# A change to a kernel

A Trainium2 kernel in raw Bass. Each change is traced through the code before it is run; then its result is given, and at the end why.

## The inputs

From the reference program:

~~~python
kernel_name = 'mk_gps_d1_gnn_r8_3be802'
~~~

The reference program's inputs, by name, type and shape:

~~~text
x: float32 [1250, 1024]
src: int32 [41250]
dst: int32 [41250]
L0_gnn_rms_w: float32 [1024]
L0_gnn_W_down: float32 [1024, 256]
L0_gnn_Wl: float32 [256, 256]
L0_gnn_Wr: float32 [256, 256]
L0_gnn_att: float32 [4, 64]
L0_gnn_W_up: float32 [256, 1024]
L0_mix_W_q: float32 [1024, 1024]
L0_mix_W_k: float32 [1024, 1024]
L0_mix_W_v: float32 [1024, 1024]
L0_ffn_gate_w: float32 [2, 1024]
L0_ffn_w1: float32 [2, 1024, 512]
L0_ffn_b1: float32 [2, 512]
L0_ffn_w2: float32 [2, 512, 1024]
L0_ffn_b2: float32 [2, 1024]
L0_ffn_sw1: float32 [1024, 512]
L0_ffn_sb1: float32 [512]
L0_ffn_sw2: float32 [512, 1024]
L0_ffn_sb2: float32 [1024]
~~~

## The kernel

This version passes the check below. Parts that the changes do not touch are left out, as marked.

~~~python
import numpy as np
import concourse.bass as bass
from concourse import mybir
from contextlib import ExitStack
f32, i32, bf16 = mybir.dt.float32, mybir.dt.int32, mybir.dt.bfloat16
ALU = mybir.AluOpType
ACT = mybir.ActivationFunctionType
AXX = mybir.AxisListType.X
N, D, HID, H, E = 1250, 1024, 256, 4, 41250
DH = HID // H
PR, T = 125, 10
NB, BR = 5, 250
KD = D // 128
G = 10
BLOCKS = E // G
EP = E // PR
QC = -(-(BLOCKS + N) // 128)
SLOTS = QC + T - 1
ROW = 125
ROWS = E // ROW
FH = 512
XLW, XRW = HID + H, HID + 2 * H
ACT_J = 9
RING = 4
BIG = 1.0e30
RNE = 12582912.0
NEG_SLOPE = 0.2
assert E == BLOCKS * G == PR * EP == ROWS * ROW and EP % G == 0 and QC == NB * KD + 2
class Steps:
    def __init__(self, eng, sem):
        self.eng, self.sem, self.done, self.turn = eng, sem, 0, 0
    def add(self, ins):
        ins.then_inc(self.sem, 1)
        self.done += 1
    def wait(self):
        self.eng.wait_ge(self.sem, self.turn + self.done)
    def link(self, ins):
        self.add(ins)
        self.wait()
    def enter(self, i, per):
        self.start, self.per, self.done = self.done, per, 0
        self.turn = i * per + self.start
    def leave(self, times):
        assert self.done == self.per, (self.done, self.per)
        self.done, self.turn = self.start + times * self.per, 0
def gps_layer(nc, x, src, dst, rms_w, W_down, Wl, Wr, att, W_up, W_q, W_k, W_v,
              gate_w, w1, b1, w2, b2, sw1, sb1, sw2, sb2, out):
    dram = lambda name, shape, dt=f32: nc.dram_tensor(name, shape, dt, kind="Internal").ap()
# ... lines 49 to 52 left out
    q_d = dram("q_d", (NB, 128, KD * BR))
# ... lines 54 to 57 left out
    with ExitStack() as ctx:
        sb = lambda name, shape, dt=f32: ctx.enter_context(nc.sbuf_tensor(name, shape, dt))
        sem = lambda name: ctx.enter_context(nc.semaphore(name))
        WT = sb("WT", [128, 3 * KD * D])
        arena = sb("arena", [128, RING * G * XLW + G * HID])
        blk = sb("blk", [128, 6500])
        wraw = sb("wraw", [128, 2, D])
        wt = WT[:, :].rearrange("p (w k e) -> p w k e", w=3, k=KD)
        w1s = WT[:, 0:3 * 4096].rearrange("p (e k h) -> p e k h", e=3, k=KD)
        w2s = WT[:, 3 * 4096:6 * 4096].rearrange("p (e k d) -> p e k d", e=3, k=4)
        def third(a, n):
            return WT[:, 2 * KD * D + a:2 * KD * D + a + n]
# ... lines 70 to 80 left out
        def second(a, n):
            return WT[:, KD * D + a:KD * D + a + n]
# ... lines 83 to 87 left out
        shiftA, shiftB, before = (second(7632 + PR * i, PR)[0:PR] for i in range(3))
# ... lines 89 to 92 left out
        XL = arena[:, 0:RING * G * XLW].rearrange("p (r j w) -> p r j w", r=RING, j=G)
        msg = arena[:, RING * G * XLW:].rearrange("p (j f) -> p j f", j=G)
        XB = blk[:, 0:2000].rearrange("p (k r) -> p k r", k=KD)
        KVb = blk[:, 2000:4000].rearrange("p (k r) -> p k r", k=KD)
        Qb = blk[:, 4000:6000].rearrange("p (k r) -> p k r", k=KD)
        RH = arena[:, 0:QC * 265].rearrange("p (q w) -> p q w", q=QC)
        acc = blk[0:PR, 0:T * 265].rearrange("p (t w) -> p t w", t=T)
        RH_END = QC * 265
        def lane(a, *shape):
            n = int(np.prod(shape))
            v = arena[:, RH_END + a:RH_END + a + n]
            return v.rearrange("p (j w) -> p j w", w=shape[1]) if len(shape) == 2 else v
        ML = lane(0, QC, H)
        NL = lane(168, QC)
        PF = lane(210, QC + 1)
        FW = lane(254, QC, H)
        BW = lane(422, QC, H)
        FL = lane(590, QC, 9)
        FG = lane(968, QC, 9)
        ends = lane(1346, 4, H)
        edge_pen = lane(1362, 2, QC)
        carry = lane(1446, 3, H)
        XL2 = blk[0:PR, 2650:2650 + T * XLW].rearrange("p (t w) -> p t w", t=T)
        iota_n = blk[:, 5250:5250 + N]
        x1T = arena[:, 0:2000].rearrange("p (k r) -> p k r", k=KD)
        x2T = arena[:, 2000:4000].rearrange("p (k r) -> p k r", k=KD)
        sqT = arena[:, 4000:6000].rearrange("p (k r) -> p k r", k=KD)
        yT = sqT
        hT = arena[:, 6000:9000].rearrange("p (j r) -> p j r", j=12)
        gT = arena[:, 9000:9000 + 2 * N].rearrange("p (k r) -> p k r", k=2)
        xrow = blk[0:PR, 0:2 * D].rearrange("p (k d) -> p k d", k=2)
        qT = blk[:, 2048:4048].rearrange("p (k r) -> p k r", k=KD)
        yrow = blk[0:PR, 4096:4096 + 2 * D].rearrange("p (k d) -> p k d", k=2)
        diff = sb("diff", [128, 128])
        ident = sb("ident", [128, 128])
        ones = sb("ones", [128, 128])
# ... lines 129 to 149 left out
        TAB = sb("TAB", [128, KD, 2 * G], i32)
        XR = sb("XR", [128, RING, XRW])
# ... lines 152 to 157 left out
        MR = sb("MR", [128, QC, H])
        DN = sb("DN", [128, QC, H])
        avg = sb("avg", [128, 128])
        eps = sb("eps", [128, 1])
        gw = sb("gw", [128, KD, 2])
        gwd = sb("gwd", [128, KD])
        b1s = sb("b1s", [128, 12])
        b2s = sb("b2s", [128, 3, KD])
        vb = sb("vb", [128, 2, BR])
        sq = sb("sq", [128, 2, 2 * BR])
        laneT = sq[:, :, :].rearrange("p a b -> p (a b)")[0:H, 0:774].rearrange("p (a l) -> p a l", a=6)
        msk = sq[:, 0, :].rearrange("p (e r) -> p e r", e=2)
        gwb = arena[:, 11500:11500 + KD * 128].rearrange("p (k m) -> p k m", k=KD)
        hot = vb[:, :, :].rearrange("p a b -> p (a b)")[:, 0:3 * PR].rearrange("p (k n) -> p k n", k=3)
        nrm = sb("nrm", [128, 2 * BR])
        gacc = sb("gacc", [128, KD])
        gpart = sb("gpart", [128, KD])
        ps = [ctx.enter_context(nc.psum_tensor(f"ps{i}", [128, 512], f32)) for i in range(8)]
        consts = sem("consts"); dv = sem("dv"); av = sem("av"); pl = sem("pl"); passed = sem("passed")
        ld_small = sem("ld_small"); ld_edges = sem("ld_edges"); ld_x = sem("ld_x"); ld_wd = sem("ld_wd")
        tab_ready = sem("tab_ready"); tab_stored = sem("tab_stored")
# ... lines 179 to 184 left out
        xT_stored = sem("xT_stored"); hT_pe = sem("hT_pe"); hT_act = sem("hT_act"); lr_pe = sem("lr_pe")
        lr_dve = sem("lr_dve"); tabs_ready = sem("tabs_ready"); tabs_stored = sem("tabs_stored")
        w_ld = [sem("w_ld0"), sem("w_ld1")]
        w_pe = sem("w_pe"); w_act = sem("w_act")
# ... lines 189 to 191 left out
        o_stored = [sem("o_stored0"), sem("o_stored1")]
        xb_here = sem("xb_here"); kvq_pe = sem("kvq_pe"); sq_act = sem("sq_act")
        kv_dve = sem("kv_dve"); sq_pe = sem("sq_pe"); norm_act = sem("norm_act")
        block_dve = sem("block_dve"); q_stored = sem("q_stored")
# ... lines 196 to 200 left out
        hot_ready = sem("hot_ready"); slot_pe = sem("slot_pe"); slot_dve = sem("slot_dve")
        self_ready = sem("self_ready"); self_act = sem("self_act"); gnn_ready = sem("gnn_ready")
        gT_pe = sem("gT_pe"); gT_dve = sem("gT_dve")
        ff_w = sem("ff_w"); ff_small = sem("ff_small"); gate_ready = sem("gate_ready")
        xq_here = sem("xq_here"); x1_pe = sem("x1_pe"); x1_dve = sem("x1_dve"); mean_pe = sem("mean_pe")
        cen_dve = sem("cen_dve"); sqr_act = sem("sqr_act"); var_pe = sem("var_pe"); dev_act = sem("dev_act")
        x2_dve = sem("x2_dve"); gate_pe = sem("gate_pe"); mask_dve = sem("mask_dve"); h_pe = sem("h_pe")
        h_dve = sem("h_dve"); h_act = sem("h_act"); y_pe = sem("y_pe"); y_dve = sem("y_dve")
        yT_pe = sem("yT_pe"); yr_act = sem("yr_act"); yr_dve = sem("yr_dve"); out_stored = sem("out_stored")
        block = ctx.enter_context(nc.Block())
        def alone(eng, s, value):
            eng.wait_ge(s, value)
            eng.sem_inc(passed)
        @block.sync
        def _(sp):
            for s in (xT_stored, q_stored, out_stored, *o_stored):
                sp.sem_inc(s)
            sp.dma_start(heads_i, dst[::ROW].rearrange("(a r) -> a r", a=1), allow_slow_non_contiguous=True).then_inc(ld_edges, 16)
            sp.dma_start(src_sb, src.rearrange("(p e) -> p e", p=PR)).then_inc(ld_edges, 16)
            sp.dma_start(dst_sb, dst.rearrange("(p e) -> p e", p=PR)).then_inc(ld_edges, 16)
            sp.dma_start(x_all, x.rearrange("(t p) d -> p t d", p=PR)).then_inc(ld_x, 16)
            sp.dma_start(att8[:, :], att.rearrange("h d -> (h d)").partition_broadcast(128)).then_inc(ld_small, 16)
            sp.dma_start(rmsw[:, :], rms_w.rearrange("(k p) -> p k", p=128), allow_slow_non_contiguous=True).then_inc(ld_small, 16)
            sp.dma_start(gw[:, :, 0], gate_w[0].rearrange("(k p) -> p k", p=128), allow_slow_non_contiguous=True).then_inc(ff_small, 16)
            sp.dma_start(gw[:, :, 1], gate_w[1].rearrange("(k p) -> p k", p=128), allow_slow_non_contiguous=True).then_inc(ff_small, 16)
            for e, (a, c) in enumerate(((b1[0], b2[0]), (b1[1], b2[1]), (sb1, sb2))):
                sp.dma_start(b1s[:, 4 * e:4 * e + 4], a.rearrange("(k p) -> p k", p=128), allow_slow_non_contiguous=True).then_inc(ff_small, 16)
                sp.dma_start(b2s[:, e], c.rearrange("(k p) -> p k", p=128), allow_slow_non_contiguous=True).then_inc(ff_small, 16)
            sp.dma_start(wd, W_down.rearrange("(k p) h -> p k h", p=128)).then_inc(ld_wd, 16)
            sp.dma_start(wl, Wl.rearrange("(k p) h -> p k h", p=128)).then_inc(ld_wd, 16)
# ... lines 231 to 233 left out
            sp.wait_ge(index_ready, 1)
            sp.dma_start(n_d.rearrange("(q p) a -> p (q a)", p=128), ngf[:, :], allow_slow_non_contiguous=True).then_inc(nodes_stored, 16)
            with sp.Fori(0, NB) as b:
                sp.wait_ge(xT_act, 1 + 2 * b + 2)
                sp.wait_ge(xT_dve, 1 + 2 * b + 2)
                sp.dma_start(xnT_d[bass.ds(b, 1)].rearrange("a p f -> (a p) f"),
                             xnTb.rearrange("p k r -> p (k r)")).then_inc(xT_stored, 16)
            sp.wait_ge(tabs_ready, 1)
            sp.dma_start(xl_tab.rearrange("(t p) w -> p t w", p=PR), XLs).then_inc(tabs_stored, 16)
            sp.dma_start(xr_tab.rearrange("(t p) w -> p t w", p=PR), XRs).then_inc(tabs_stored, 16)
            sp.wait_ge(xT_pe, 1 + 4 * NB)
            for w, W in enumerate((W_k, W_q, W_v)):
                with sp.Fori(0, KD // 2) as i:
# ... lines 247 to 253 left out
            def load_x(b):
                sp.dma_start(XB.rearrange("p k r -> p (k r)"),
                             xnT_d[bass.ds(b, 1)].rearrange("a p f -> (a p) f")).then_inc(xb_here, 16)
            def store_chunk(q, e):
                alone(sp, sums, RING + q + 1)
                sp.dma_start(o_d[bass.ds(q, 1)].rearrange("a p f -> (a p) f"), oo[:, e % 2, :]).then_inc(o_stored[e % 2], 16)
                sp.dma_start(m_d[bass.ds(q * 128, 128), :],
                             MR[:, bass.ds(q, 1), :].rearrange("p a h -> p (a h)")).then_inc(stats_stored, 16)
            def edge_block(b, more):
                for e in range(KD):
                    store_chunk(KD * b + e, e)
                    if e == KD - 2 and more:
                        alone(sp, kvq_pe, 1 + KD * b + KD)
                        load_x(b + 1)
                alone(sp, block_dve, 1 + b + 1)
                sp.dma_start(q_d[bass.ds(b, 1)].rearrange("a p f -> (a p) f"),
                             Qb.rearrange("p k r -> p (k r)")).then_inc(q_stored, 16)
            load_x(0)
            with sp.Fori(0, NB - 1) as b:
                edge_block(b, True)
            edge_block(NB - 1, False)
            for q in range(NB * KD, QC):
                store_chunk(q, q)
            sp.wait_ge(kvq_pe, 1 + NB * KD)
            for e, (a, c) in enumerate(((w1[0], w2[0]), (w1[1], w2[1]), (sw1, sw2))):
                sp.dma_start(w1s[:, e], a.rearrange("(k p) h -> p k h", p=128)).then_inc(ff_w, 16)
                sp.dma_start(w2s[:, e], c.rearrange("(k p) d -> p k d", p=128)).then_inc(ff_w, 16)
            sp.dma_start(wraw[:, :, :], W_up.rearrange("(k p) d -> p k d", p=128)).then_inc(ff_w, 16)
            sp.wait_ge(stats_stored, 16 * QC)
            sp.wait_ge(nodes_stored, 16)
            sp.dma_start(ML, m_d.rearrange("(l j) h -> l j h", j=QC)).then_inc(lanes_here, 16)
            sp.dma_start(NL, n_d.rearrange("(l j) a -> l (j a)", j=QC)).then_inc(lanes_here, 16)
            sp.wait_ge(o_stored[0], 1 + 16 * (QC // 2))
            sp.wait_ge(o_stored[1], 1 + 16 * (QC // 2))
            sp.dma_start(RH[:, :, 0:HID], o_d.rearrange("q p f -> p q f")).then_inc(o_here, 16)
            sp.wait_ge(q_stored, 1 + 16 * NB)
            sp.dma_start(XL2, xl_tab.rearrange("(t p) w -> p t w", p=PR)).then_inc(xl2_here, 16)
            sp.wait_ge(factors_ready, 1)
            sp.dma_start(f_d.rearrange("(l j) w -> l j w", j=QC), FL).then_inc(factors_stored, 16)
            sp.wait_ge(factors_stored, 16)
            sp.dma_start(FG, f_d.rearrange("(q p) w -> p q w", p=128)).then_inc(factors_here, 16)
            sp.wait_ge(gT_pe, NB)
            with sp.Fori(0, NB) as b:
                alone(sp, x1_dve, 1 + KD * b)
                sp.dma_start(xrow, x[bass.ds(b * BR, BR), :].rearrange("(k p) d -> p k d", p=PR)).then_inc(xq_here, 16)
                sp.dma_start(qT.rearrange("p k r -> p (k r)"),
                             q_d[bass.ds(b, 1)].rearrange("a p f -> (a p) f")).then_inc(xq_here, 16)
                alone(sp, yr_act, 1 + 2 * b + 2)
                alone(sp, yr_dve, 1 + 2 * b + 2)
                sp.dma_start(out[bass.ds(b * BR, BR), :].rearrange("(k p) d -> p k d", p=PR), yrow).then_inc(out_stored, 16)
            sp.wait_ge(out_stored, 1 + 16 * NB)
        @block.gpsimd
        def _(pool):
            g = nc.gpsimd
            at = Steps(pool, pl)
            g.memset(bidx[:, QC:], 0)
            g.memset(eps[:, :], 1e-5).then_inc(consts, 1)
            g.iota(diff[:, :], pattern=[[1, 128]], base=0, channel_multiplier=-1, allow_small_or_imprecise_dtypes=True).then_inc(consts, 1)
            g.iota(cols[:, :], pattern=[[1, 128]], base=0, channel_multiplier=0, allow_small_or_imprecise_dtypes=True).then_inc(consts, 1)
            g.iota(gid[:, :], pattern=[[128, QC]], base=0, channel_multiplier=1, allow_small_or_imprecise_dtypes=True).then_inc(consts, 1)
            g.iota(nid[:, :], pattern=[[PR, T]], base=0, channel_multiplier=1, allow_small_or_imprecise_dtypes=True).then_inc(consts, 1)
            pool.wait_ge(rows_wanted, 1)
            for t in range(T):
                g.indirect_dma_start(row_i[:, t, :], None, dst.rearrange("(r w) -> r w", w=ROW),
                                     bass.IndirectOffsetOnAxis(ridx[:, t:t + 1], 0)).then_inc(rows_here, 16)
            pool.wait_ge(index_ready, 1)
            pool.wait_ge(tab_stored, 16)
            pool.wait_ge(tabs_stored, 32)
            at.link(g.tensor_copy(bcol[:, 0:1], bidx[:, 0:1]))
            g.indirect_dma_start(TAB[:, 0, :], None, edge_tab[:, :],
                                 bass.IndirectOffsetOnAxis(bcol[:, 0:1], 0)).then_inc(tab_here[0], 16)
            def gather(q, e, uses, last=False):
                r, nxt = e % RING, (e + 1) % KD
                alone(pool, sums, RING + q + 1 - RING)
                if not last:
                    at.add(g.tensor_copy(bcol[:, nxt:nxt + 1], bidx[:, bass.ds(q + 1, 1)]))
                at.add(g.tensor_copy(ncol[:, r:r + 1], nidx[:, bass.ds(q, 1)]))
                alone(pool, pl, at.turn + at.done)
                if not last:
                    g.indirect_dma_start(TAB[:, nxt, :], None, edge_tab[:, :],
                                         bass.IndirectOffsetOnAxis(bcol[:, nxt:nxt + 1], 0)).then_inc(tab_here[nxt], 16)
                alone(pool, tab_here[e], 16 * uses)
                g.indirect_dma_start(XR[:, r, :], None, xr_tab[:, :],
                                     bass.IndirectOffsetOnAxis(ncol[:, r:r + 1], 0)).then_inc(xl_here[r], 16)
                for j in range(G):
                    g.indirect_dma_start(XL[:, r, j, :], None, xl_tab[:, :],
                                         bass.IndirectOffsetOnAxis(TAB[:, e, j:j + 1], 0)).then_inc(xl_here[r], 16)
            with pool.Fori(0, NB) as b:
                at.enter(b, 2 * KD)
                for e in range(KD):
                    gather(KD * b + e, e, b + 1)
            at.leave(NB)
            gather(NB * KD, 0, NB + 1)
            gather(NB * KD + 1, 1, NB + 1, last=True)
            pool.wait_ge(block_dve, 1 + NB)
            pool.wait_ge(q_stored, 1 + 16 * NB)
            g.iota(iota_n, pattern=[[1, N]], base=0, channel_multiplier=0, allow_small_or_imprecise_dtypes=True).then_inc(consts, 1)
        @block.scalar
        def _(act):
# ... lines 353 to 367 left out
            for w in range(3):
# ... lines 369 to 374 left out
                with act.Fori(0, KD // 2) as i:
                    for k in range(2):
# ... lines 377 to 380 left out
                        last.then_inc(w_act, 1)
            def weigh(q, e):
                r = e % RING
                act.wait_ge(scores, q + 1)
                a.activation(sc[:, r], sc[:, r], ACT.Exp).then_inc(exps, 1)
                act.wait_ge(exps, q + 1)
                for j in range(ACT_J):
                    for h in range(H):
                        m = XL[:, r, j, h * DH:h * DH + DH]
                        last = a.mul(m, m, sc[:, r, j, h:h + 1])
                last.then_inc(mul_act, 1)
            weigh(0, 0)
            weigh(1, 1)
            with act.Fori(0, NB) as b:
                for e in range(KD):
# ... lines 396 to 399 left out
                    if e >= 2:
                        alone(act, kv_dve, 1 + u - 1)
                        alone(act, sq_pe, u - 1)
                    act.wait_ge(kvq_pe, 1 + u + 1)
                    a.copy(vb[:, k, :], ps[2 + k][:, 0:BR])
                    a.copy(Qb[:, e, :], ps[k][:, BR:2 * BR])
                    a.activation(sq[:, k, :], ps[k][:, 0:2 * BR], ACT.Square).then_inc(sq_act, 1)
                    if e == KD - 1:
                        act.wait_ge(sq_pe, KD * b + KD)
                        a.activation(nrm[:, :], ps[4][:, 0:2 * BR], ACT.Sqrt).then_inc(norm_act, 1)
                    weigh(u + 2, e + 2)
            act.wait_ge(shift_ready, 1)
            a.activation(FL[:, :, 0:H], FL[:, :, 0:H], ACT.Exp).then_inc(factor_act, 1)
            act.wait_ge(self_ready, 1)
            a.activation(es[:, 0], es[:, 0], ACT.Exp).then_inc(self_act, 1)
            act.wait_ge(ff_small, 16 * 8)
            with act.Fori(0, NB) as b:
                alone(act, yT_pe, 1 + 4 * b)
                act.wait_ge(cen_dve, b + 1)
                a.activation(sqT, x2T, ACT.Square).then_inc(sqr_act, 1)
                alone(act, x2_dve, 1 + b)
                act.wait_ge(var_pe, b + 1)
                a.activation(nrm[:, 0:BR], ps[3][:, 0:BR], ACT.Sqrt, bias=eps[:, :]).then_inc(dev_act, 1)
                for j in range(12):
                    if j < 8:
                        act.wait_ge(h_dve, 8 * b + j + 1)
                        a.activation(hT[:, j], hT[:, j], ACT.Relu, bias=b1s[:, j:j + 1]).then_inc(h_act, 1)
                    else:
                        act.wait_ge(h_pe, 12 * b + j + 1)
                        a.activation(hT[:, j], ps[j % 2][:, 0:BR], ACT.Relu, bias=b1s[:, j:j + 1]).then_inc(h_act, 1)
                alone(act, out_stored, 1 + 16 * b)
                for k in range(2):
                    act.wait_ge(yT_pe, 1 + 4 * b + 2 * k + 1)
                    a.copy(yrow[:, k, 0:512], ps[4 + 2 * k][0:PR, :]).then_inc(yr_act, 1)
        @block.vector
        def _(dve):
            for s in (x1_dve, block_dve, x2_dve, xT_dve, lr_dve, kv_dve, slot_dve, y_dve, mask_dve, yr_dve, *([sums] * RING)):
                dve.sem_inc(s)
            v = nc.vector
            at = Steps(dve, dv)
            bc = lambda ap, shape: ap.to_broadcast(shape)
            TT, TS, STT, RED = v.tensor_tensor, v.tensor_scalar, v.scalar_tensor_tensor, v.tensor_reduce
# ... lines 442 to 463 left out
            at.link(RED(ix[:, 0, 0:T], cmp1[:, :, 0:ROW], AXX, ALU.add))
            STT(ix[:, 2, 0:T], ix[:, 1, 0:T], float(ROW), ix[:, 0, 0:T], ALU.mult, ALU.add).then_inc(first_edges, 1)
            dve.wait_ge(first_edges, 1)
            first = ix[:, 2, 0:T]
            def floor_div(to, a, d, margin, w):
                at.link(TS(ix[:, w, 0:T], a, 1.0 / d, -margin, ALU.mult, ALU.add))
                at.link(TS(to, ix[:, w, 0:T], RNE, -RNE, ALU.add, ALU.add))
# ... lines 471 to 670 left out
            with dve.Fori(0, SLOTS // 3) as i:
# ... lines 672 to 679 left out
                for k in range(3):
# ... lines 681 to 683 left out
                    alone(dve, slot_dve, 1 + s)
                    dve.wait_ge(slot_pe, 1 + s + 1)
                    TT(at_t, at_t, ps[k][0:PR, 0:265], ALU.add).then_inc(slot_dve, 1)
            dve.wait_ge(slot_dve, 1 + SLOTS)
            has = acc[:, :, 264:265]
            wide = lambda ap: ap.to_broadcast([PR, T, H])
            at.link(TS(es[:, 1, :, 0:1], has, -1.0, 1.0, ALU.mult, ALU.add))
            at.link(TT(es[:, 0], esel[:, :, :], wide(es[:, 1, :, 0:1]), ALU.mult))
            at.link(TT(es[:, 1], es[:, 0], acc[:, :, HID + H:HID + 2 * H], ALU.add))
            TT(es[:, 0], esel[:, :, :], es[:, 1], ALU.subtract).then_inc(self_ready, 1)
            dve.wait_ge(self_act, 1)
            dve.wait_ge(xl2_here, 16)
# ... lines 696 to 704 left out
            for b in range(NB):
                dve.wait_ge(gT_pe, b + 1)
                v.tensor_copy(gT[:, :, b * BR:b * BR + BR], ps[3 + b % 2][:, 0:2 * BR].rearrange("p (k r) -> p k r", k=2)).then_inc(gT_dve, 1)
            dve.wait_ge(ff_small, 16 * 8)
            TT(gwd[:, :], gw[:, :, 1], gw[:, :, 0], ALU.subtract)
            TT(b2s[:, 0], b2s[:, 0], b2s[:, 1], ALU.add)
            dve.wait_ge(ld_small, 32)
            at.link(v.memset(msk[:, :, :], 0.0))
            at.link(TT(b2s[:, 0], b2s[:, 0], b2s[:, 2], ALU.add))
            v.tensor_copy(gwb[:, :, :], gwd[:, :, None].to_broadcast([128, KD, 128])).then_inc(gate_ready, 1)
            with dve.Fori(0, NB) as b:
                at.enter(b, 1)
                alone(dve, y_dve, 1 + KD * b)
                for e in range(KD):
                    dve.wait_ge(x1_pe, KD * b + e + 1)
                    STT(x1T[:, e], qT[:, e], gacc[:, e:e + 1], ps[e % 2][:, 0:BR], ALU.mult, ALU.add).then_inc(x1_dve, 1)
                dve.wait_ge(mean_pe, b + 1)
                TT(x2T, x1T, ps[2][:, None, 0:BR].to_broadcast([128, KD, BR]), ALU.subtract).then_inc(cen_dve, 1)
                dve.wait_ge(dev_act, b + 1)
                at.link(v.reciprocal(nrm[:, 0:BR], nrm[:, 0:BR]))
                TT(x2T, x2T, nrm[:, None, 0:BR].to_broadcast([128, KD, BR]), ALU.mult).then_inc(x2_dve, 1)
                dve.wait_ge(gate_pe, b + 1)
                TS(msk[:, 0, :], ps[2][:, 0:BR], 0.0, None, ALU.is_le)
                TS(msk[:, 1, :], ps[2][:, 0:BR], 0.0, None, ALU.is_gt).then_inc(mask_dve, 1)
                alone(dve, mask_dve, 1 + b + 1)
                for j in range(8):
                    dve.wait_ge(h_pe, 12 * b + j + 1)
                    TT(hT[:, j], ps[j % 2][:, 0:BR], msk[:, j // 4, :], ALU.mult).then_inc(h_dve, 1)
                for e in range(KD):
                    dve.wait_ge(y_pe, KD * b + e + 1)
                    STT(yT[:, e], ps[e % 2][:, 0:BR], b2s[:, 0, e:e + 1], x1T[:, e], ALU.add, ALU.add).then_inc(y_dve, 1)
                alone(dve, out_stored, 1 + 16 * b)
                for k in range(2):
                    dve.wait_ge(yT_pe, 1 + 4 * b + 2 * k + 2)
                    v.tensor_copy(yrow[:, k, 512:], ps[5 + 2 * k][0:PR, :]).then_inc(yr_dve, 1)
        @block.tensor
        def _(pe):
            for s in (w_pe, kvq_pe, hT_pe, lr_pe, yT_pe, xT_pe, slot_pe):
                pe.sem_inc(s)
            mm = nc.tensor.matmul
            def chain(out_ap, pairs, start=True, stop=True):
                for n, (l, r) in enumerate(pairs):
                    last = mm(out_ap, l, r, start=start and n == 0, stop=stop and n == len(pairs) - 1)
                return last
            pe.wait_ge(dv, 1)
            pe.wait_ge(heads_f, 1)
            mm(ps[7][:, 0:ROWS], ones[0:1, :], heads[0:1], start=True, stop=True).then_inc(heads_bc, 1)
            pe.wait_ge(first_edges, 1)
            chain(ps[6][0:PR, 0:T], [(shiftA, ix[:, 2, 0:T]), (shiftB, ix[:, 2, 1:T + 1])]).then_inc(next_edges, 1)
            pe.wait_ge(unaligned, 1)
            mm(ps[5][0:PR, 0:T], before, ix[:, 7, 0:T], start=True, stop=True)
            mm(ps[5][0:PR, 16:16 + T], ones[0:PR, 0:PR], ix[:, 7, 0:T], start=True, stop=True).then_inc(unaligned_sums, 1)
            pe.wait_ge(hits, 1)
            chain(ps[4][:, 0:2 * QC], [p for t in range(T) for p in
                  ((stepR[:, t, :], hitA[:, t, :]), (onesb[:, :], hitB[:, t, :]))]).then_inc(group_counts, 1)
            pe.wait_ge(wd_ready, 1)
            with pe.Fori(0, NB) as b:
                for k in range(2):
                    for h in range(2):
# ... lines 764 to 767 left out
                        for c in range(4):
                            last = nc.tensor.transpose(ps[2 * k + h][:, c * PR:c * PR + PR],
                                                       wraw[0:PR, k, (4 * h + c) * 128:(4 * h + c) * 128 + 128], ident[0:PR, 0:PR])
                        last.then_inc(xT_pe, 1)
                alone(pe, xT_act, 1 + 2 * b + 2)
                alone(pe, xT_dve, 1 + 2 * b + 2)
# ... lines 774 to 793 left out
            with pe.Fori(0, NB) as b:
                alone(pe, xb_here, 16 * (b + 1))
                for e in range(KD):
# ... lines 797 to 800 left out
                    for w, to in ((0, ps[k][:, 0:BR]), (1, ps[k][:, BR:2 * BR]), (2, ps[2 + k][:, 0:BR])):
                        last = chain(to, [(wt[:, w, c, e * 128:e * 128 + 128], XB[:, c, :]) for c in range(KD)])
                    last.then_inc(kvq_pe, 1)
                    for s in ([e - 1] if e else []) + ([e] if e == KD - 1 else []):
                        alone(pe, sq_act, 1 + KD * b + s + 1)
# ... lines 806 to 818 left out
            with pe.Fori(0, SLOTS // 3) as i:
                for k in range(3):
# ... lines 821 to 823 left out
                    alone(pe, hot_ready, s + 1)
                    mm(ps[k][0:PR, 0:265], hot[:, k, :], RH[:, bass.ds(qq, 1), :].rearrange("p a w -> p (a w)"), start=True, stop=True).then_inc(slot_pe, 1)
            pe.wait_ge(gnn_ready, 1)
            for b in range(NB):
                if b >= 2:
                    pe.wait_ge(gT_dve, b - 1)
                for h in range(2):
                    for k in range(2):
                        last = nc.tensor.transpose(ps[3 + b % 2][:, h * BR + k * PR:h * BR + k * PR + PR],
                                                   acc[:, 2 * b + k, h * 128:h * 128 + 128], ident[0:PR, 0:PR])
                last.then_inc(gT_pe, 1)
            pe.wait_ge(gT_dve, NB)
            pe.wait_ge(ff_w, 16 * 7)
            pe.wait_ge(gate_ready, 1)
            with pe.Fori(0, NB) as b:
                alone(pe, xq_here, 32 * (b + 1))
                alone(pe, y_dve, 1 + KD * b)
                for e in range(KD):
                    if e >= 2:
                        alone(pe, x1_dve, 1 + KD * b + e - 1)
                    to = ps[e % 2]
                    cut = slice(e * 128, e * 128 + 128)
                    mm(to[:, 0:PR], xrow[:, 0, cut], ident[0:PR, 0:PR], start=True, stop=False)
                    mm(to[:, PR:BR], xrow[:, 1, cut], ident[0:PR, 0:PR], start=False, stop=False)
                    chain(to[:, 0:BR], [(wraw[:, k, cut], gT[:, k, bass.ds(b * BR, BR)]) for k in range(2)], start=False).then_inc(x1_pe, 1)
                alone(pe, x1_dve, 1 + KD * b + KD)
                alone(pe, mask_dve, 1 + b)
                chain(ps[2][:, 0:BR], [(avg[:, :], x1T[:, k]) for k in range(KD)]).then_inc(mean_pe, 1)
                alone(pe, sqr_act, b + 1)
                chain(ps[3][:, 0:BR], [(avg[:, :], sqT[:, k]) for k in range(KD)]).then_inc(var_pe, 1)
                alone(pe, x2_dve, 1 + b + 1)
                chain(ps[2][:, 0:BR], [(gwb[:, k, :], x2T[:, k]) for k in range(KD)]).then_inc(gate_pe, 1)
                for j in range(12):
                    x, c = j // 4, (j % 4) * 128
                    if 2 <= j < 10:
                        alone(pe, h_dve, 8 * b + j - 1)
                    elif j >= 10:
                        alone(pe, h_act, 12 * b + j - 1)
                    chain(ps[j % 2][:, 0:BR], [(w1s[:, x, k, c:c + 128], x2T[:, k]) for k in range(KD)]).then_inc(h_pe, 1)
                alone(pe, h_act, 12 * b + 12)
                for e in range(KD):
                    if e >= 2:
                        alone(pe, y_dve, 1 + KD * b + e - 1)
                    chain(ps[e % 2][:, 0:BR], [(w2s[:, j // 4, j % 4, e * 128:e * 128 + 128], hT[:, j]) for j in range(12)]).then_inc(y_pe, 1)
                alone(pe, y_dve, 1 + KD * b + KD)
                alone(pe, yr_act, 1 + 2 * b)
                alone(pe, yr_dve, 1 + 2 * b)
                for k in range(2):
                    for h in range(2):
                        for c in range(4):
                            last = nc.tensor.transpose(ps[4 + 2 * k + h][0:PR, c * 128:c * 128 + 128],
                                                       yT[:, 4 * h + c, k * PR:k * PR + PR], ident[:, :])
                        last.then_inc(yT_pe, 1)
_INS = ["x", "src", "dst", "L0_gnn_rms_w", "L0_gnn_W_down", "L0_gnn_Wl", "L0_gnn_Wr", "L0_gnn_att", "L0_gnn_W_up",
        "L0_mix_W_q", "L0_mix_W_k", "L0_mix_W_v", "L0_ffn_gate_w", "L0_ffn_w1", "L0_ffn_b1", "L0_ffn_w2",
        "L0_ffn_b2", "L0_ffn_sw1", "L0_ffn_sb1", "L0_ffn_sw2", "L0_ffn_sb2"]
def kernel(**inputs):
# ... lines 881 to 886 left out
    for name in _INS:
        a = _np.ascontiguousarray(inputs[name])
        arrays[f"in_{name}_dram"] = a
        args.append(nc.dram_tensor(f"in_{name}_dram", a.shape, _mybir.dt.from_np(a.dtype), kind="ExternalInput").ap())
    args.append(nc.dram_tensor("out_0_dram", (1250, 1024), _mybir.dt.float32, kind="ExternalOutput").ap())
# ... lines 892 to 895 left out
~~~

## The check

Each version is built for the chip and then run in the instruction-level simulator with its race detector on. The run must end, and the outputs must be finite and agree with the reference within bounds. A version can fail by a data race, a semaphore race, a deadlock, NaN or inf, wrong values, a read of memory that it has not written, or a refusal by the build. The simulator fills memory that was never written with NaN and refuses most reads of bytes that still belong to an earlier tile. The race detector takes semaphore waits and drains, with what follows from them, as order. Queue order serves between TensorE's matmuls and transposes, except in the row-tile case below; on another engine it does not order a compute instruction's write after an earlier compute instruction's read, whatever the distance. It also counts as data races, when nothing orders them, two engines on one PSUM bank and 32-partition quadrant, reads included; two matmuls from different row tiles of one tiling mode into one bank and quadrant; and two Pool instructions in which different Q7 cores both read or both write the same 16 partitions, the cores being counted from each operand's start partition. A wait on an engine's compute instruction covers its earlier compute instructions. Most reads of SBUF or PSUM bytes last written under another tensor's name are refused, padding included.

## Change 1, to the kernel above

~~~diff
--- before.py
+++ after.py
@@ -114,15 +114,14 @@
         carry = lane(1446, 3, H)
         XL2 = blk[0:PR, 2650:2650 + T * XLW].rearrange("p (t w) -> p t w", t=T)
         iota_n = blk[:, 5250:5250 + N]
-        x1T = arena[:, 0:2000].rearrange("p (k r) -> p k r", k=KD)
-        x2T = arena[:, 2000:4000].rearrange("p (k r) -> p k r", k=KD)
-        sqT = arena[:, 4000:6000].rearrange("p (k r) -> p k r", k=KD)
-        yT = sqT
-        hT = arena[:, 6000:9000].rearrange("p (j r) -> p j r", j=12)
-        gT = arena[:, 9000:9000 + 2 * N].rearrange("p (k r) -> p k r", k=2)
-        xrow = blk[0:PR, 0:2 * D].rearrange("p (k d) -> p k d", k=2)
-        qT = blk[:, 2048:4048].rearrange("p (k r) -> p k r", k=KD)
-        yrow = blk[0:PR, 4096:4096 + 2 * D].rearrange("p (k d) -> p k d", k=2)
+        xrow = arena[0:PR, 0:2 * D].rearrange("p (k d) -> p k d", k=2)
+        qT = arena[:, 2048:4048].rearrange("p (k r) -> p k r", k=KD)
+        sqT = qT
+        gT = arena[:, 4048:4048 + 2 * N].rearrange("p (k r) -> p k r", k=2)
+        rows8 = lambda ap: ap.rearrange("p (k r) -> p k r", k=KD)
+        x1T = [rows8(arena[:, a:a + 2000]) for a in (6548, 8548)]
+        x2T = [rows8(arena[:, 10548:12548]), rows8(blk[:, 0:2000])]
+        hT = blk[:, 2000:5000].rearrange("p (j r) -> p j r", j=12)
         diff = sb("diff", [128, 128])
         ident = sb("ident", [128, 128])
         ones = sb("ones", [128, 128])
@@ -166,12 +165,14 @@
         vb = sb("vb", [128, 2, BR])
         sq = sb("sq", [128, 2, 2 * BR])
         laneT = sq[:, :, :].rearrange("p a b -> p (a b)")[0:H, 0:774].rearrange("p (a l) -> p a l", a=6)
-        msk = sq[:, 0, :].rearrange("p (e r) -> p e r", e=2)
-        gwb = arena[:, 11500:11500 + KD * 128].rearrange("p (k m) -> p k m", k=KD)
+        part = sq[:, :, :].rearrange("p a b -> p (a b)").rearrange("p (k r) -> p k r", k=4)
+        msk = vb[:, :, :]
         hot = vb[:, :, :].rearrange("p a b -> p (a b)")[:, 0:3 * PR].rearrange("p (k n) -> p k n", k=3)
         nrm = sb("nrm", [128, 2 * BR])
         gacc = sb("gacc", [128, KD])
         gpart = sb("gpart", [128, KD])
+        yrow = [blk[0:PR, 5000:5000 + D].rearrange("p (k d) -> p k d", k=2),
+                XR[0:PR, :, :].rearrange("p a b -> p (a b)")[:, 0:D].rearrange("p (k d) -> p k d", k=2)]
         ps = [ctx.enter_context(nc.psum_tensor(f"ps{i}", [128, 512], f32)) for i in range(8)]
         consts = sem("consts"); dv = sem("dv"); av = sem("av"); pl = sem("pl"); passed = sem("passed")
         ld_small = sem("ld_small"); ld_edges = sem("ld_edges"); ld_x = sem("ld_x"); ld_wd = sem("ld_wd")
@@ -201,19 +202,19 @@
         hot_ready = sem("hot_ready"); slot_pe = sem("slot_pe"); slot_dve = sem("slot_dve")
         self_ready = sem("self_ready"); self_act = sem("self_act"); gnn_ready = sem("gnn_ready")
         gT_pe = sem("gT_pe"); gT_dve = sem("gT_dve")
-        ff_w = sem("ff_w"); ff_small = sem("ff_small"); gate_ready = sem("gate_ready")
-        xq_here = sem("xq_here"); x1_pe = sem("x1_pe"); x1_dve = sem("x1_dve"); mean_pe = sem("mean_pe")
+        ff_w = sem("ff_w"); ff_small = sem("ff_small");
+        xrow_here = sem("xrow_here"); q_here = sem("q_here"); slices_dve = sem("slices_dve"); x1_pe = sem("x1_pe"); x1_dve = sem("x1_dve"); mean_pe = sem("mean_pe")
         cen_dve = sem("cen_dve"); sqr_act = sem("sqr_act"); var_pe = sem("var_pe"); dev_act = sem("dev_act")
         x2_dve = sem("x2_dve"); gate_pe = sem("gate_pe"); mask_dve = sem("mask_dve"); h_pe = sem("h_pe")
         h_dve = sem("h_dve"); h_act = sem("h_act"); y_pe = sem("y_pe"); y_dve = sem("y_dve")
-        yT_pe = sem("yT_pe"); yr_act = sem("yr_act"); yr_dve = sem("yr_dve"); out_stored = sem("out_stored")
+        yT_pe = sem("yT_pe"); yr_act = sem("yr_act"); yr_dve = sem("yr_dve"); out_stored = [sem("out_stored0"), sem("out_stored1")]
         block = ctx.enter_context(nc.Block())
         def alone(eng, s, value):
             eng.wait_ge(s, value)
             eng.sem_inc(passed)
         @block.sync
         def _(sp):
-            for s in (xT_stored, q_stored, out_stored, *o_stored):
+            for s in (xT_stored, q_stored, *o_stored, *out_stored):
                 sp.sem_inc(s)
             sp.dma_start(heads_i, dst[::ROW].rearrange("(a r) -> a r", a=1), allow_slow_non_contiguous=True).then_inc(ld_edges, 16)
             sp.dma_start(src_sb, src.rearrange("(p e) -> p e", p=PR)).then_inc(ld_edges, 16)
@@ -292,16 +293,29 @@
             sp.dma_start(f_d.rearrange("(l j) w -> l j w", j=QC), FL).then_inc(factors_stored, 16)
             sp.wait_ge(factors_stored, 16)
             sp.dma_start(FG, f_d.rearrange("(q p) w -> p q w", p=128)).then_inc(factors_here, 16)
-            sp.wait_ge(gT_pe, NB)
-            with sp.Fori(0, NB) as b:
-                alone(sp, x1_dve, 1 + KD * b)
-                sp.dma_start(xrow, x[bass.ds(b * BR, BR), :].rearrange("(k p) d -> p k d", p=PR)).then_inc(xq_here, 16)
+            def load_rows(b):
+                sp.dma_start(xrow, x[bass.ds(b * BR, BR), :].rearrange("(k p) d -> p k d", p=PR)).then_inc(xrow_here, 16)
+            def load_q(b):
                 sp.dma_start(qT.rearrange("p k r -> p (k r)"),
-                             q_d[bass.ds(b, 1)].rearrange("a p f -> (a p) f")).then_inc(xq_here, 16)
-                alone(sp, yr_act, 1 + 2 * b + 2)
-                alone(sp, yr_dve, 1 + 2 * b + 2)
-                sp.dma_start(out[bass.ds(b * BR, BR), :].rearrange("(k p) d -> p k d", p=PR), yrow).then_inc(out_stored, 16)
-            sp.wait_ge(out_stored, 1 + 16 * NB)
+                             q_d[bass.ds(b, 1)].rearrange("a p f -> (a p) f")).then_inc(q_here, 16)
+            def store_rows(b):
+                for h in range(2):
+                    alone(sp, yr_act, 1 + 2 * b + h + 1)
+                    alone(sp, yr_dve, 1 + 2 * b + h + 1)
+                    sp.dma_start(out[bass.ds(b * BR, BR), h * 512:h * 512 + 512].rearrange("(k p) d -> p k d", p=PR),
+                                 yrow[h]).then_inc(out_stored[h], 16)
+            sp.wait_ge(slot_dve, 1 + SLOTS)
+            load_rows(0)
+            load_q(0)
+            with sp.Fori(0, NB - 1) as b:
+                alone(sp, x1_pe, KD * b + KD)
+                load_rows(b + 1)
+                alone(sp, slices_dve, 3 * b + 2)
+                load_q(b + 1)
+                store_rows(b)
+            store_rows(NB - 1)
+            for h in range(2):
+                sp.wait_ge(out_stored[h], 1 + 16 * NB)
         @block.gpsimd
         def _(pool):
             g = nc.gpsimd
@@ -413,13 +427,15 @@
             act.wait_ge(self_ready, 1)
             a.activation(es[:, 0], es[:, 0], ACT.Exp).then_inc(self_act, 1)
             act.wait_ge(ff_small, 16 * 8)
-            with act.Fori(0, NB) as b:
-                alone(act, yT_pe, 1 + 4 * b)
+            def squares(b, odd):
                 act.wait_ge(cen_dve, b + 1)
-                a.activation(sqT, x2T, ACT.Square).then_inc(sqr_act, 1)
-                alone(act, x2_dve, 1 + b)
+                a.activation(sqT, x2T[odd], ACT.Square).then_inc(sqr_act, 1)
+            def deviations(b, first=False):
+                if not first:
+                    alone(act, x2_dve, b)
                 act.wait_ge(var_pe, b + 1)
-                a.activation(nrm[:, 0:BR], ps[3][:, 0:BR], ACT.Sqrt, bias=eps[:, :]).then_inc(dev_act, 1)
+                a.activation(nrm[:, 0:BR], ps[2][:, 0:BR], ACT.Sqrt, bias=eps[:, :]).then_inc(dev_act, 1)
+            def feed_forward(b, odd, more):
                 for j in range(12):
                     if j < 8:
                         act.wait_ge(h_dve, 8 * b + j + 1)
@@ -427,13 +443,22 @@
                     else:
                         act.wait_ge(h_pe, 12 * b + j + 1)
                         a.activation(hT[:, j], ps[j % 2][:, 0:BR], ACT.Relu, bias=b1s[:, j:j + 1]).then_inc(h_act, 1)
-                alone(act, out_stored, 1 + 16 * b)
-                for k in range(2):
-                    act.wait_ge(yT_pe, 1 + 4 * b + 2 * k + 1)
-                    a.copy(yrow[:, k, 0:512], ps[4 + 2 * k][0:PR, :]).then_inc(yr_act, 1)
+                if more:
+                    squares(b + 1, 1 - odd)
+                    deviations(b + 1)
+                for h in range(2):
+                    alone(act, out_stored[h], 1 + 16 * b)
+                    act.wait_ge(yT_pe, 4 * b + 2 * h + 1)
+                    a.copy(yrow[h][:, 0, :], ps[6][0:PR, :]).then_inc(yr_act, 1)
+            squares(0, 0)
+            deviations(0, first=True)
+            with act.Fori(0, NB // 2) as i:
+                for odd in range(2):
+                    feed_forward(2 * i + odd, odd, True)
+            feed_forward(NB - 1, 0, False)
         @block.vector
         def _(dve):
-            for s in (x1_dve, block_dve, x2_dve, xT_dve, lr_dve, kv_dve, slot_dve, y_dve, mask_dve, yr_dve, *([sums] * RING)):
+            for s in (block_dve, xT_dve, lr_dve, kv_dve, slot_dve, y_dve, yr_dve, *([sums] * RING)):
                 dve.sem_inc(s)
             v = nc.vector
             at = Steps(dve, dv)
@@ -707,39 +732,83 @@
                 v.tensor_copy(gT[:, :, b * BR:b * BR + BR], ps[3 + b % 2][:, 0:2 * BR].rearrange("p (k r) -> p k r", k=2)).then_inc(gT_dve, 1)
             dve.wait_ge(ff_small, 16 * 8)
             TT(gwd[:, :], gw[:, :, 1], gw[:, :, 0], ALU.subtract)
-            TT(b2s[:, 0], b2s[:, 0], b2s[:, 1], ALU.add)
-            dve.wait_ge(ld_small, 32)
-            at.link(v.memset(msk[:, :, :], 0.0))
+            at.link(TT(b2s[:, 0], b2s[:, 0], b2s[:, 1], ALU.add))
             at.link(TT(b2s[:, 0], b2s[:, 0], b2s[:, 2], ALU.add))
-            v.tensor_copy(gwb[:, :, :], gwd[:, :, None].to_broadcast([128, KD, 128])).then_inc(gate_ready, 1)
-            with dve.Fori(0, NB) as b:
-                at.enter(b, 1)
-                alone(dve, y_dve, 1 + KD * b)
-                for e in range(KD):
-                    dve.wait_ge(x1_pe, KD * b + e + 1)
-                    STT(x1T[:, e], qT[:, e], gacc[:, e:e + 1], ps[e % 2][:, 0:BR], ALU.mult, ALU.add).then_inc(x1_dve, 1)
+            def residual(b, odd, e):
+                dve.wait_ge(x1_pe, KD * b + e + 1)
+                STT(x1T[odd][:, e], qT[:, e], gacc[:, e:e + 1], ps[3 + e % 2][:, 0:BR], ALU.mult, ALU.add).then_inc(x1_dve, 1)
+            def add_slices(s):
+                at.link(TT(part, s[:, 0:4], s[:, 4:8], ALU.add))
+                at.link(TT(part[:, 0:2], part[:, 0:2], part[:, 2:4], ALU.add))
+                TT(part[:, 0], part[:, 0], part[:, 1], ALU.add).then_inc(slices_dve, 1)
+            def centre(b, odd):
+                dve.wait_ge(x1_dve, KD * b + KD)
+                add_slices(x1T[odd])
                 dve.wait_ge(mean_pe, b + 1)
-                TT(x2T, x1T, ps[2][:, None, 0:BR].to_broadcast([128, KD, BR]), ALU.subtract).then_inc(cen_dve, 1)
+                TT(x2T[odd], x1T[odd], ps[5][:, None, 0:BR].to_broadcast([128, KD, BR]), ALU.subtract).then_inc(cen_dve, 1)
+            def sum_squares(b):
+                dve.wait_ge(sqr_act, b + 1)
+                add_slices(sqT)
+            def normalise(b, odd):
                 dve.wait_ge(dev_act, b + 1)
                 at.link(v.reciprocal(nrm[:, 0:BR], nrm[:, 0:BR]))
-                TT(x2T, x2T, nrm[:, None, 0:BR].to_broadcast([128, KD, BR]), ALU.mult).then_inc(x2_dve, 1)
+                TT(x2T[odd], x2T[odd], nrm[:, None, 0:BR].to_broadcast([128, KD, BR]), ALU.mult).then_inc(x2_dve, 1)
+            def gate_sums(b, odd):
+                dve.wait_ge(x2_dve, b + 1)
+                at.link(TS(part[:, 0], x2T[odd][:, 0], gwd[:, 0:1], None, ALU.mult))
+                for k in range(1, KD):
+                    ins = STT(part[:, 0], x2T[odd][:, k], gwd[:, k:k + 1], part[:, 0], ALU.mult, ALU.add)
+                    if k < KD - 1:
+                        at.link(ins)
+                ins.then_inc(slices_dve, 1)
+            def masks(b, hidden):
+                if hidden is not None:
+                    alone(dve, h_dve, hidden)
                 dve.wait_ge(gate_pe, b + 1)
-                TS(msk[:, 0, :], ps[2][:, 0:BR], 0.0, None, ALU.is_le)
-                TS(msk[:, 1, :], ps[2][:, 0:BR], 0.0, None, ALU.is_gt).then_inc(mask_dve, 1)
-                alone(dve, mask_dve, 1 + b + 1)
+                TS(msk[:, 0, :], ps[5][:, 0:BR], 0.0, None, ALU.is_le)
+                TS(msk[:, 1, :], ps[5][:, 0:BR], 0.0, None, ALU.is_gt).then_inc(mask_dve, 1)
+            def feed_forward(b, odd, more):
+                alone(dve, mask_dve, b + 1)
                 for j in range(8):
                     dve.wait_ge(h_pe, 12 * b + j + 1)
                     TT(hT[:, j], ps[j % 2][:, 0:BR], msk[:, j // 4, :], ALU.mult).then_inc(h_dve, 1)
+                    if more:
+                        if j == 0:
+                            alone(dve, q_here, 16 * (b + 2))
+                        residual(b + 1, 1 - odd, j)
+                if more:
+                    centre(b + 1, 1 - odd)
+                    sum_squares(b + 1)
                 for e in range(KD):
                     dve.wait_ge(y_pe, KD * b + e + 1)
-                    STT(yT[:, e], ps[e % 2][:, 0:BR], b2s[:, 0, e:e + 1], x1T[:, e], ALU.add, ALU.add).then_inc(y_dve, 1)
-                alone(dve, out_stored, 1 + 16 * b)
-                for k in range(2):
-                    dve.wait_ge(yT_pe, 1 + 4 * b + 2 * k + 2)
-                    v.tensor_copy(yrow[:, k, 512:], ps[5 + 2 * k][0:PR, :]).then_inc(yr_dve, 1)
+                    STT(x1T[odd][:, e], ps[e % 2][:, 0:BR], b2s[:, 0, e:e + 1], x1T[odd][:, e], ALU.add, ALU.add).then_inc(y_dve, 1)
+                    if more and e == 0:
+                        normalise(b + 1, 1 - odd)
+                    if more and e == 1:
+                        gate_sums(b + 1, 1 - odd)
+                    if more and e == 3:
+                        masks(b + 1, 8 * b + 8)
+                for h in range(2):
+                    alone(dve, out_stored[h], 1 + 16 * b)
+                    dve.wait_ge(yT_pe, 4 * b + 2 * h + 2)
+                    v.tensor_copy(yrow[h][:, 1, :], ps[7][0:PR, :]).then_inc(yr_dve, 1)
+            dve.wait_ge(q_here, 16)
+            for e in range(KD):
+                residual(0, 0, e)
+            centre(0, 0)
+            sum_squares(0)
+            normalise(0, 0)
+            gate_sums(0, 0)
+            masks(0, None)
+            with dve.Fori(0, NB // 2) as i:
+                at.enter(i, 2 * 12)
+                for odd in range(2):
+                    feed_forward(2 * i + odd, odd, True)
+            at.leave(NB // 2)
+            feed_forward(NB - 1, 0, False)
         @block.tensor
         def _(pe):
-            for s in (w_pe, kvq_pe, hT_pe, lr_pe, yT_pe, xT_pe, slot_pe):
+            for s in (w_pe, kvq_pe, hT_pe, lr_pe, xT_pe, slot_pe):
                 pe.sem_inc(s)
             mm = nc.tensor.matmul
             def chain(out_ap, pairs, start=True, stop=True):
@@ -834,46 +903,70 @@
                 last.then_inc(gT_pe, 1)
             pe.wait_ge(gT_dve, NB)
             pe.wait_ge(ff_w, 16 * 7)
-            pe.wait_ge(gate_ready, 1)
-            with pe.Fori(0, NB) as b:
-                alone(pe, xq_here, 32 * (b + 1))
+            def residual(b, e, first=False):
+                if e >= 2 or not first:
+                    alone(pe, x1_dve, KD * b + e - 1)
+                to = ps[3 + e % 2]
+                cut = slice(e * 128, e * 128 + 128)
+                mm(to[:, 0:PR], xrow[:, 0, cut], ident[0:PR, 0:PR], start=True, stop=False)
+                mm(to[:, PR:BR], xrow[:, 1, cut], ident[0:PR, 0:PR], start=False, stop=False)
+                chain(to[:, 0:BR], [(wraw[:, k, cut], gT[:, k, bass.ds(b * BR, BR)]) for k in range(2)], start=False).then_inc(x1_pe, 1)
+            def over_lanes(step, to, weights, done):
+                alone(pe, slices_dve, step)
+                mm(to[:, 0:BR], weights[:, :], part[:, 0], start=True, stop=True).then_inc(done, 1)
+            mean = lambda b: over_lanes(3 * b + 1, ps[5], avg, mean_pe)
+            variance = lambda b: over_lanes(3 * b + 2, ps[2], avg, var_pe)
+            gate = lambda b: over_lanes(3 * b + 3, ps[5], ones, gate_pe)
+            def feed_forward(b, odd, more):
+                alone(pe, x2_dve, b + 1)
                 alone(pe, y_dve, 1 + KD * b)
-                for e in range(KD):
-                    if e >= 2:
-                        alone(pe, x1_dve, 1 + KD * b + e - 1)
-                    to = ps[e % 2]
-                    cut = slice(e * 128, e * 128 + 128)
-                    mm(to[:, 0:PR], xrow[:, 0, cut], ident[0:PR, 0:PR], start=True, stop=False)
-                    mm(to[:, PR:BR], xrow[:, 1, cut], ident[0:PR, 0:PR], start=False, stop=False)
-                    chain(to[:, 0:BR], [(wraw[:, k, cut], gT[:, k, bass.ds(b * BR, BR)]) for k in range(2)], start=False).then_inc(x1_pe, 1)
-                alone(pe, x1_dve, 1 + KD * b + KD)
-                alone(pe, mask_dve, 1 + b)
-                chain(ps[2][:, 0:BR], [(avg[:, :], x1T[:, k]) for k in range(KD)]).then_inc(mean_pe, 1)
-                alone(pe, sqr_act, b + 1)
-                chain(ps[3][:, 0:BR], [(avg[:, :], sqT[:, k]) for k in range(KD)]).then_inc(var_pe, 1)
-                alone(pe, x2_dve, 1 + b + 1)
-                chain(ps[2][:, 0:BR], [(gwb[:, k, :], x2T[:, k]) for k in range(KD)]).then_inc(gate_pe, 1)
                 for j in range(12):
                     x, c = j // 4, (j % 4) * 128
                     if 2 <= j < 10:
                         alone(pe, h_dve, 8 * b + j - 1)
                     elif j >= 10:
                         alone(pe, h_act, 12 * b + j - 1)
-                    chain(ps[j % 2][:, 0:BR], [(w1s[:, x, k, c:c + 128], x2T[:, k]) for k in range(KD)]).then_inc(h_pe, 1)
-                alone(pe, h_act, 12 * b + 12)
+                    chain(ps[j % 2][:, 0:BR], [(w1s[:, x, k, c:c + 128], x2T[odd][:, k]) for k in range(KD)]).then_inc(h_pe, 1)
+                    if more and j < KD:
+                        if j == 0:
+                            alone(pe, xrow_here, 16 * (b + 2))
+                        residual(b + 1, j)
+                    if more and j == 9:
+                        mean(b + 1)
                 for e in range(KD):
-                    if e >= 2:
+                    if e < 2:
+                        alone(pe, h_act, 12 * b + 11 + e)
+                    else:
                         alone(pe, y_dve, 1 + KD * b + e - 1)
-                    chain(ps[e % 2][:, 0:BR], [(w2s[:, j // 4, j % 4, e * 128:e * 128 + 128], hT[:, j]) for j in range(12)]).then_inc(y_pe, 1)
-                alone(pe, y_dve, 1 + KD * b + KD)
-                alone(pe, yr_act, 1 + 2 * b)
-                alone(pe, yr_dve, 1 + 2 * b)
-                for k in range(2):
-                    for h in range(2):
+                    steps = [(w2s[:, j // 4, j % 4, e * 128:e * 128 + 128], hT[:, j]) for j in range(12)]
+                    if e == 0:
+                        chain(ps[0][:, 0:BR], steps[:11], stop=False)
+                        alone(pe, h_act, 12 * b + 12)
+                        chain(ps[0][:, 0:BR], steps[11:], start=False).then_inc(y_pe, 1)
+                    else:
+                        chain(ps[e % 2][:, 0:BR], steps).then_inc(y_pe, 1)
+                    if more and e == 0:
+                        variance(b + 1)
+                    if more and e == 3:
+                        gate(b + 1)
+                for h in range(2):
+                    alone(pe, y_dve, 1 + KD * b + 4 * h + 4)
+                    for k, copied in enumerate((yr_act, yr_dve)):
+                        alone(pe, copied, 2 * b + h)
                         for c in range(4):
-                            last = nc.tensor.transpose(ps[4 + 2 * k + h][0:PR, c * 128:c * 128 + 128],
-                                                       yT[:, 4 * h + c, k * PR:k * PR + PR], ident[:, :])
+                            last = nc.tensor.transpose(ps[6 + k][0:PR, c * 128:c * 128 + 128],
+                                                       x1T[odd][:, 4 * h + c, k * PR:k * PR + PR], ident[:, :])
                         last.then_inc(yT_pe, 1)
+            pe.wait_ge(xrow_here, 16)
+            for e in range(KD):
+                residual(0, e, first=True)
+            mean(0)
+            variance(0)
+            gate(0)
+            with pe.Fori(0, NB // 2) as i:
+                for odd in range(2):
+                    feed_forward(2 * i + odd, odd, True)
+            feed_forward(NB - 1, 0, False)
 _INS = ["x", "src", "dst", "L0_gnn_rms_w", "L0_gnn_W_down", "L0_gnn_Wl", "L0_gnn_Wr", "L0_gnn_att", "L0_gnn_W_up",
         "L0_mix_W_q", "L0_mix_W_k", "L0_mix_W_v", "L0_ffn_gate_w", "L0_ffn_w1", "L0_ffn_b1", "L0_ffn_w2",
         "L0_ffn_b2", "L0_ffn_sw1", "L0_ffn_sb1", "L0_ffn_sw2", "L0_ffn_sb2"]
~~~

### Trace

**Step 1. Hunks in order.**
- Views: `xrow`, `qT` (= `sqT`), `gT`, two `x1T`, `x2T[0]` in `arena`; `x2T[1]`, `hT` in `blk`; `yT` gone.
- `part` over `sq`, `msk` over `vb`, `yrow[0]` in `blk` 5000:6024, `yrow[1]` in `XR`; `gwb` gone.
- Semaphores: `xrow_here`, `q_here`, `slices_dve` and two `out_stored` are added; `gate_ready` and `xq_here` go.
- SP: loads of block b+1 run ahead; output is stored in two column halves.
- ACT: `squares`, `deviations`, `feed_forward`; copies read only `ps[6]`.
- DVE: start increments of `x1_dve`, `x2_dve`, `mask_dve` go; slice sums, masks and residuals are interleaved.
- PE: start increment of `yT_pe` goes; residual in banks 3/4, mean and gate in 5, variance in 2, h and y in 0/1, output transposes in 6/7.

**Step 2. Does the first load overwrite live RH bytes?** QC = 42, so RH is `arena` 0:11130. SP waits `slot_dve, 1 + SLOTS` = 52 before `load_rows(0)`. Each `slot_dve` increment follows a `slot_pe` wait, so every printed matmul read of RH has ended. `gT` at 4048:6548 is written by DVE itself afterwards. `q_d` was ordered earlier by `q_stored`. The left-out lines 696-704 cannot be inspected. The printed accesses close.

**Step 3. Are xrow and qT reloaded too early?** For b=0, `load_rows(1)` waits `x1_pe` 8: all eight residual groups. `load_q(1)` waits `slices_dve` 2, the end of the second slice sum, the last reader of `sqT`. Its chain includes `sqr_act` 1, ACT's write. ACT writes `sqT` over `qT` only after `cen_dve`, which follows DVE's wait on `x1_dve` 8. PE and DVE wait 32 on their own load semaphores for block 1. For b=3 the numbers are 32 and 11, by the same formula.

**Step 4. Is `part` overwritten while PE reads it?** Slice counts are 3b+1, 3b+2, 3b+3.
- Sum of squares waits `sqr_act`, which follows `cen_dve`, which follows `mean_pe`.
- Gate sums come after `dev_act`, which follows `var_pe`.
- The next block's centre follows `gate_pe` in `masks`.

In-place additions are linked. Links per block are 2+2+1+7 = 12, matching `at.enter(i, 2 * 12)` for two blocks; `leave(2)` is consistent.

**Step 5. Do the double buffers hold?** Block 2's residual writes `x1T[0]`, last read by block 0's transposes. DVE ended block 0 waiting `yT_pe` 4·0+2·1+2 = 4, all four transpose groups. `x2T[0]` has likewise passed the h matmuls. `hT` rows 0-7 are rewritten after DVE's last `y_pe` wait; rows 8-11 after `h_pe` of the new block, later in PE order than the old y matmuls. `msk` is rewritten after `h_dve` 8b+8. These close.

**Step 6. Can the interleave deadlock?** For block 0 PE issues h0, residual(1,0), h1, residual(1,1), and so on. h2 waits `h_dve` 1. DVE masks h0, then takes residual 0 after `x1_pe` 9. After h9, PE's mean waits `slices_dve` 4, which DVE reaches after eight residuals. ACT reaches `squares(1)` after h11; PE needs `h_act` 12 for y0, which precedes squares. The variance wait of 5 is met by DVE's slice sum. Gate follows y3 and waits 6; DVE gives it after y1. DVE's mask then waits `gate_pe` 2. No cycle appears.

**Step 7. Banks 0 to 5.** h_j waits for the read of h_(j-2): j=9 waits `h_dve` 8b+8, j=11 waits `h_act` 12b+10. y0 starts after `h_act` 12b+11, which frees bank 0, and adds the twelfth term after 12b+12. y_e waits `y_dve` 1+8b+e−1, correct with the start increment kept for `y_dve`. Residual e waits `x1_dve` 8b+e−1, correct because that start increment was removed. Mean's and gate's uses of bank 5 are separated by the chain of step 4; the variance bank is freed through `dev_act` before the next block.

**Step 8. Do the output banks wait for their copies?** Each half uses both banks: `ps[6 + k][0:PR, ...]` for h=0 and again for h=1. The guard is `alone(pe, copied, 2 * b + h)`. `yr_dve` is still in the list that DVE raises with `dve.sem_inc(s)`, so it starts at 1. Before b=0, h=1 the guard asks for 1, already met. With one copy finished the value would be 2.

For `yr_act` the start line is left out. In the passing code PE waited `yr_act, 1 + 2 * b` before any transpose, while ACT's first copy waited on those transposes; it had to start at 1. SP's `1 + 2 * b + h + 1` also counts from 1 on both.

**Step 9. Does another wait order them?** For h=1, PE first waits `y_dve, 1 + KD * b + 8`. That proves y7's STT has ended, but DVE issues its copy after that STT. DVE's copy `v.tensor_copy(yrow[h][:, 1, :], ps[7][0:PR, :])` for h=0 starts about when PE is released. PE then transposes into `ps[7]` with no increment from that copy required. ACT's copy of `ps[6]` is no better ordered. The later `yT_pe` waits order copies after transposes, not the reverse. The Trainium skill's PSUM page says the hardware does not arbitrate two engines on one bank and quadrant: a collision raises an error and colliding reads mostly return wrong data. Across blocks the guard is also one short, but the next block's `y_dve` waits cover the last DVE copy.

**Step 10. Remaining places.** `yrow` rewrites wait `out_stored[h]` ≥ 1+16b, with SP's start increment: b=1 needs 17, one completed store. `XR` has 1056 columns, enough for 1024. `gwd` and `b2s` are ordered by links before use. The removed `ld_small` wait has no printed consumer in the new tail.

**Step 11. Forecast.** The only fault found is the guard of step 8, off by one against the start increment. It leaves a TensorE write and a DVE read of bank 7, and a TensorE write and an ACT read of bank 6, unordered in every block. The race detector should report this already in block 0; wrong values would be only a consequence.

Verdict before the run: it fails with a data race (chance of passing: 4 in 100).

### Result

The version failed with a data race.

~~~text
PsumBankConflict: PSUM bank conflict (core 0): PE WRITE(ps6) and the earlier Activation READ(ps6) both use PSUM bank 6, partitions 0-31, and nothing orders them: the earlier instruction is Activation instruction #1766 and engine PE is only synchronized with Activation instructions through #1765.
Prior Instruction I-1906 : ACT TensorCopy wait:S[yT_pe]>=R[Activation_tmp_1903] out=[dt.float32@blk_set+5000:[[6500, 125], [1, 512]]] in=[dt.float32@ps6_set:[[512, 125], [1, 512]]]  update:S[yr_act]++1
Current Instruction I-4923 :  PE Matmult out=[dt.float32@ps6_set:[[512, 125], [1, 128]]] in=[dt.float32@ident_set:[[128, 128], [1, 128]], dt.float32@arena_set+7548:[[12960, 128], [1, 125]]] start_tensor_calc=True stop_tensor_calc=True is_transpose=True tile_size=(128, 128) tile_position=(0, 0) 
~~~

## Trying a fix

Step 8 of the trace already found this fault: `2 * b + h` omits the start increment that `yr_act` and `yr_dve` carry. Activation I-1906 reads `ps6`, and PE I-4923 rewrites bank 6 for the second half without waiting for it. Both semaphores need one more count; bank 7 has the same slip.

~~~diff
--- before.py
+++ after.py
@@ -953,5 +953,5 @@
                     alone(pe, y_dve, 1 + KD * b + 4 * h + 4)
                     for k, copied in enumerate((yr_act, yr_dve)):
-                        alone(pe, copied, 2 * b + h)
+                        alone(pe, copied, 1 + 2 * b + h)
                         for c in range(4):
                             last = nc.tensor.transpose(ps[6 + k][0:PR, c * 128:c * 128 + 128],
~~~

For h=1 PE now requires the h=0 copy, and for the next block's h=0 it requires both earlier copies, in banks 6 and 7. No cycle arises: each required copy needs only transposes already issued and an earlier output store. `yr_act` likely starts at 1, as the SP waits imply; a start at 0 would deadlock. A different fault hidden behind the first report is the main remaining risk, and the printed waits show none. Chance of passing: 90 in 100.

The patched version passed the check.

The pass confirms that counting the start increment orders both copies before their banks are reused; it is no proof for a chip, where the patched version was not run. The patch cures the fault. It gives up the unsafe overlap of a half's transposes with the previous copy of the same bank. The try's "likely starts at 1" guessed at a left-out line; a start at 0 would have deadlocked at the first guard.

## Why change 1 failed

The deciding rule is the check's: two engines on one PSUM bank and 32-partition quadrant need a wait between them, which the Trainium skill's PSUM page shares. Before the change each half had its own banks, 4 to 7 in all, and `1 + 2 * b` stood ahead of all transposes. A chip would be harmed where the accesses overlap, which is likely here: that page gives `PSUM_COLLISION` and mostly wrong data for colliding reads (not run).

The trace in hindsight. The forecast was right. Steps 8 and 9 decided it, and they hold. Recounted: 51 slots, 12 links per block, `x1_pe` 9 for the first residual of block 1, and `slices_dve` 4, 5 and 6 for that block. Step 8 rested partly on a left-out line, the start of `yr_act`, inferred from the earlier kernel's guard; the pass of the patched version agrees with it. Step 2 could not inspect the left-out tail work, which the patched version leaves untouched. The message settles the bank 6 pair; the bank 7 pair has the same guard and was not reported.

To carry over. When output banks are reused within a loop trip, recount each reuse guard from its semaphore's start value, and ask whether the value demanded before the second use can be reached without the first copy.
